# A change to a kernel

A Trainium2 kernel in raw Bass. Each change is traced through the code before it is run; then its result is given, and at the end why.

## The inputs

From the reference program:

~~~python
kernel_name = 'mk_gnn_preln_d4_gnn_r8_87cd6f'
~~~

The reference program's inputs, by name, type and shape:

~~~text
x: float32 [12500, 32]
src: int32 [200000]
dst: int32 [200000]
edge_attr_32: float32 [200000, 32]
edge_type_86: int32 [200000]
edge_weight: float32 [200000]
L0_gnn_W: float32 [32, 32]
L0_gnn_b: float32 [32]
L0_gnn_eps: float32 [1]
L1_gnn_weight: float32 [16, 32, 32]
L1_gnn_w_comp: float32 [86, 16]
L1_gnn_self_loop_weight: float32 [32, 32]
L1_gnn_A1_w: float32 [32, 32]
L1_gnn_A1_b: float32 [32]
L1_gnn_A2_w: float32 [32, 32]
L1_gnn_A2_b: float32 [32]
L1_gnn_rel_emb: float32 [86, 32]
L2_gnn_W: float32 [32, 32]
L2_gnn_b: float32 [32]
L3_gnn_W: float32 [32, 32]
L3_gnn_b: float32 [32]
~~~

## The kernel

This version passes the check below. Parts that the changes do not touch are left out, as marked.

~~~python
import concourse.bass as bass
from concourse import mybir
from contextlib import ExitStack
F32 = mybir.dt.float32
I32 = mybir.dt.int32
BF16 = mybir.dt.bfloat16
ALU = mybir.AluOpType
ACT = mybir.ActivationFunctionType
AX = mybir.AxisListType
P = 128
N_NODES, N_EDGES, D = 12500, 200000, 32
RELS, BASES = 86, 16
EPS = 1e-5
BLOCKS = -(-N_NODES // P)
LAST_NODES = N_NODES - (BLOCKS - 1) * P
TILES = -(-N_EDGES // P)
ROWCH = -(-TILES // P)
FULL_CH = TILES // P
TAIL_TILES = N_EDGES // P - FULL_CH * P
HALF = N_EDGES - (N_EDGES // P) * P
WB = 8
EXN = BLOCKS - 1
EXW = -(-BLOCKS // WB) - 1
EXTRAS = EXN + EXW
LOTS, HB = 4, 4
BODY = LOTS * HB
STEPS_N = -(-(EXN + TILES) // BODY) * BODY
STEPS_W = -(-(TILES + EXW) // BODY) * BODY
FIRST = (EXN, 0, EXN, EXN)
COLS = EXN + STEPS_W
XW = EXN + TILES
LAST_LOTS = -(-((TILES + EXW - 1) % BODY + 1) // HB)
C = tuple(n // BODY for n in (STEPS_W, STEPS_N, STEPS_W, STEPS_W))
BEFORE = tuple(sum(C[:l]) for l in range(5))
MAIN = (N_EDGES // P) // BODY
TAIL = STEPS_W - MAIN * BODY
P1_LOTS = -(-BLOCKS // 4)
FAR = float(1 << 20)
FEAT = BLOCKS * D
BANK = 512
GROUPS = -(-BLOCKS // 4)
BANKS = -(-FEAT // BANK)
BLOCKS_IN = BANK // D
MSG = D * BASES
ROW1 = MSG + D
PROD = MSG + 3 * D
WINW = -(-BLOCKS // WB)
ID0, ID = WINW * WB * D, 2 * WB
ORDER = (0, 1, 2, 0, 1)
PASSES = ((0, (0, 0, 0, 1)), (1, (1, 1, 2, 2)))
AHEAD = 2
YC = BASES + D
def gnn(nc, x_in, src, dst, edge_attr, etype, weight, W0, b0, eps0, W1, wcomp, wself, A1, A1b, A2, A2b,
        relemb, W2, b2, W3, b3, out):
    tableD = [nc.dram_tensor(f"table{l}", (BLOCKS * P, ROW1 if l == 1 else D), F32, kind="Internal").ap()
              for l in range(4)]
    selfD = nc.dram_tensor("self_loop_table", (BLOCKS * P, D), F32, kind="Internal").ap()
    rowsD = nc.dram_tensor("edge_rows", (ROWCH * P, 4 * P), F32, kind="Internal").ap()
    stepsD = nc.dram_tensor("step_rows", (STEPS_N, 2 * P), BF16, kind="Internal").ap()
    windowN = nc.dram_tensor("step_window_narrow", (STEPS_N, 1), I32, kind="Internal").ap()
    windowW = nc.dram_tensor("step_window_wide", (STEPS_W, 1), I32, kind="Internal").ap()
    attrD = nc.dram_tensor("attr_tail", (TAIL * P, D), F32, kind="Internal").ap()
    ctx = ExitStack()
    with ctx:
        ctx.enter_context(nc.allow_non_contiguous_dma("small weights and window offsets"))
        def sb(name, shape, dt=F32):
            return ctx.enter_context(nc.sbuf_tensor(name, shape, dt))
        def sem(name):
            return ctx.enter_context(nc.semaphore(name))
        def lotwise(name):
            return [sem(f"{name}_{h}") for h in range(LOTS)]
        def pairwise(name):
            return [sem(f"{name}_{p}") for p in range(LOTS // 2)]
        def pair(p, v):
            return v[:, 2 * p:2 * p + 2].rearrange("p h u f -> p (h u) f")
        x = sb("x", [P, BLOCKS, D])
        h = sb("h", [P, BLOCKS, D])
        t = sb("t", [P, BLOCKS, D])
        tT = sb("tT", [P, GROUPS * P])
        tabs = sb("tabs", [P, 4, COLS])
        DLOC, BLK, WGT, SRC = range(4)
        srcT = tabs[:, SRC, :].bitcast(I32)
        node = sb("node", [P, COLS], BF16)
        lastT = sb("last", [P, 2, COLS], BF16)
        lastrow = sb("lastrow", [P, LOTS, HB, 2, WB], BF16)
        selfv = sb("selfv", [P, WINW * WB])
        has_edge = sb("has_edge", [P, WINW * WB])
        selfi = sb("selfi", [P, WINW * WB], I32)
        selfidx = sb("selfidx", [P, 1], I32)
        selfrow = sb("selfrow", [P, D])
        RSRC, DST, RWGT, ETY = range(4)
        window = sb("window", [1, STEPS_N], I32)
        onehot = sb("onehot", [P, LOTS, HB, P])
        msg = sb("msg", [P, LOTS, HB, D])
        attr = sb("attr", [P, LOTS, HB, D])
        grow = sb("grow", [P, LOTS, HB, D])
        total = sb("total", [P, LOTS, HB, D])
        idx = sb("idx", [P, LOTS, HB], I32)
        iota_i = sb("iota_i", [P, P], I32)
        iota = sb("iota", [P, P])
        iotab = sb("iotab", [P, P], BF16)
        mask = sb("mask", [P, LOTS, HB, WB])
        wmask = sb("wmask", [P, LOTS, HB, WB])
        part_i = sb("part_i", [P, 1], I32)
        part = sb("part", [P, 1])
        part1 = sb("part1", [P, 1])
        thr = sb("thr", [P, EXTRAS])
        ident = sb("ident", [P, P])
        identb = sb("identb", [P, P], BF16)
        zeros = sb("zeros", [1, BANK])
        ones = sb("ones", [P, P])
        nat = sb("nat", [P, 2, P])
        wdiag = sb("wdiag", [P, 3, P])
        anat = sb("anat", [D, 2, 4, D])
        wq = sb("wq", [P, PROD])
        wparts = sb("wparts", [P, 2, PROD], BF16)
        biasrow = sb("biasrow", [1, 3, D])
        bias1 = sb("bias1", [P, 2 * D])
        relc = sb("relc", [P, YC])
        relparts = sb("relparts", [P, 3, YC], BF16)
        relrest = sb("relrest", [P, 2, YC])
        unused = sb("unused", [1, 4, LOTS, 4])
        opeps = sb("opeps", [P, 1])
        small = sb("small", [P, 6, BLOCKS])
        arena = sb("arena", [P, 19600])
        used = [0]
        def region(n, dt=F32):
            a = arena[:, used[0]:used[0] + n]
            used[0] += n
            return a if dt == F32 else a.bitcast(dt)
        raw = region(4 * ROWCH * P, I32).rearrange("p (a c e) -> p a c e", a=4, c=ROWCH)
        rows = region(ROWCH * 4 * P).rearrange("p (c a e) -> p c a e", c=ROWCH, a=4)
        rloc = region(ROWCH * P).rearrange("p (c e) -> p c e", c=ROWCH)
        wloc = region(ROWCH * P).rearrange("p (c e) -> p c e", c=ROWCH)
        rbf = region(ROWCH * P, BF16).rearrange("p (c a e) -> p c a e", c=ROWCH, a=2)
        xrow = region(4 * P).rearrange("p (a e) -> p a e", a=4)
        xattr = arena[:, 0:P * D]
        xloc = region(P)
        xbf = region(P, BF16).rearrange("p (a e) -> p a e", a=2)
        padbf = region(P, BF16)
        tcol = region(16)
        tcoli = region(16, I32)
        firstw = region(4 * ROWCH).rearrange("p (a c) -> p a c", a=4)
        firstwi = region(4 * ROWCH, I32).rearrange("p (a c) -> p a c", a=4)
        tmpi = arena[:, P * D:P * D + 2 * COLS].bitcast(I32).rearrange("p (a s) -> p a s", a=2)
        before = tT[:, 0:ROWCH * EXTRAS].rearrange("p (c w) -> p c w", c=ROWCH)
        wnat = tT[:, ROWCH * EXTRAS:ROWCH * EXTRAS + (BASES + 1) * D].rearrange("p (b o) -> p b o", b=BASES + 1)
        tflat = t[:, :, :].rearrange("p b f -> p (b f)")
        wrest, wsplit = tflat[:, 0:PROD], tflat[:, PROD:4 * PROD].bitcast(BF16)[:, 0:3 * PROD].rearrange(
            "p (a f) -> p a f", a=3)
        used[0] = 0
        wmsg = arena[:, P * D:P * D + BODY * WB * D].rearrange("p (h u w f) -> p h u w f", h=LOTS, u=HB, w=WB)
        onehotb = arena[:, P * D + BODY * WB * D:P * D + BODY * (WB * D + P // 2)].bitcast(BF16).rearrange(
            "p (h u n) -> p h u n", h=LOTS, u=HB)
        g1 = region(LOTS * HB * ROW1).rearrange("p (h u f) -> p h u f", h=LOTS, u=HB)
        prods = [v.rearrange("p (u o b) -> p u o b", u=HB, o=D) for v in (region(HB * MSG), tT[:, 0:HB * MSG])]
        rowb = region(LOTS * HB * P, BF16).rearrange("p (h u a e) -> p h u a e", h=LOTS, u=HB, a=2)
        nodeT = region(LOTS * HB * P).rearrange("p (h u e) -> p h u e", h=LOTS, u=HB)
        relT = region(LOTS * HB * P // 2, BF16).rearrange("p (h u e) -> p h u e", h=LOTS, u=HB)
        off = region(HB * 2 * P).rearrange("p (u a e) -> p u a e", u=HB, a=2)
        yc = region(LOTS * HB * YC).rearrange("p (h u f) -> p h u f", h=LOTS, u=HB)
        yprod = region(2 * HB * D).rearrange("p (u f) -> p u f", f=D)
        coef = region(LOTS * HB * BASES).rearrange("p (h u b) -> p h u b", h=LOTS, u=HB)
        score = region(LOTS * HB)
        att = region(LOTS * HB)
        away = region(HB * P).rearrange("p (u n) -> p u n", u=HB)
        assert used[0] <= 19600, used[0]
        trow = arena[:, 0:16 * ROW1].rearrange("p (r f) -> p r f", r=16)
        hparts = arena[:, 16 * ROW1:16 * ROW1 + BLOCKS * len(ORDER) * D // 2].bitcast(BF16).rearrange(
            "p (b a f) -> p b a f", b=BLOCKS, a=len(ORDER))
        partsT = tT[:, 0:6 * BANK].bitcast(BF16).rearrange("p (r b a n) -> p r b a n", r=6, b=4, a=2)
        y = t
        ps = ctx.enter_context(nc.psum_tensor("ps", [P, 8 * BANK], F32))
        acc = ps[:, 0:FEAT]
        W7 = 7 * BANK
        ps7 = ps[:, 7 * BANK:7 * BANK + HB * YC].rearrange("p (u f) -> p u f", u=HB)
        def parts_bank(g):
            at = (6 + g % 2) * BANK
            return ps[:, at:at + BANK].bitcast(BF16).rearrange("p (b a n) -> p b a n", b=4, a=2)
        def after(i, k, n, end):
            return None if end and k + n >= LOTS else (i + (k + n) // LOTS, (k + n) % LOTS)
        x_loaded = sem("x_loaded")
        loaded = sem("weights_loaded")
        ends_loaded = sem("edge_ends_loaded")
        kinds_loaded = sem("edge_kinds_loaded")
        rows_cast = sem("rows_cast")
        pads_set = sem("pads_set")
        consts = sem("consts_ready")
        ident_ready = sem("identity_ready")
        dve_chain = sem("dve_chain")
        wts_T = sem("weights_transposed")
        wts_ready = sem("weights_ready")
        rows_ready = sem("rows_ready")
        src_T = sem("sources_transposed")
        src_copied = sem("sources_copied")
        rows_out = sem("rows_written")
        before_ready = sem("before_ready")
        count_done = sem("extra_tiles_counted")
        extra_ready = sem("extra_tiles_ready")
        extra_rows = sem("extra_rows_gathered")
        extra_attr = sem("extra_attr_gathered")
        local_ready = sem("local_nodes_ready")
        xlocal_ready = sem("extra_local_ready")
        tabs_T = sem("tables_transposed")
        tabs_copied = sem("tables_copied")
        tabs_ready = sem("tables_ready")
# ... lines 207 to 260 left out
        def _(sp):
# ... lines 262 to 266 left out
            sp.dma_start(x[0:LAST_NODES, nb, :], x_in[nb * P:N_NODES, :]).then_inc(x_loaded, 16)
            def edge_rows(to, of, shift, there):
                sp.dma_start(to[:, 0:FULL_CH, :], of[shift:n_full + shift].rearrange("(c p e) -> p c e", p=P, e=P)
                             ).then_inc(there, 16)
                sp.dma_start(to[0:TAIL_TILES, FULL_CH, :],
                             of[n_full + shift:n_tail + shift].rearrange("(p e) -> p e", e=P)
                             ).then_inc(there, 16)
                sp.dma_start(to[TAIL_TILES:TAIL_TILES + 1, FULL_CH, 0:HALF - shift],
                             of[n_tail + shift:N_EDGES].rearrange("(a e) -> a e", a=1)).then_inc(there, 16)
            edge_rows(raw[:, 0], dst, 0, ends_loaded)
# ... lines 277 to 279 left out
            edge_rows(rows[:, :, RWGT, :], weight, 0, kinds_loaded)
            sp.dma_start(attrD[0:N_EDGES - MAIN * BODY * P, :], edge_attr[MAIN * BODY * P:N_EDGES, :]
                         ).then_inc(tail_ready, 16)
            at = N_EDGES - MAIN * BODY * P
            sp.dma_start(attrD[at:at + P - HALF, :], edge_attr[0:P - HALF, :]).then_inc(tail_ready, 16)
            x0 = at + P - HALF
            x1 = x0 + EXW * P
            sp.dma_start(attrD[x1:TAIL * P, :], edge_attr[0:TAIL * P - x1, :]).then_inc(tail_ready, 16)
            def put_table(l):
                for b in range(BANKS):
                    sp.wait_ge(h_ready, BANKS * l + b + 1)
                    w = slice(b * BLOCKS_IN, min((b + 1) * BLOCKS_IN, BLOCKS))
                    sp.dma_start(tableD[l].rearrange("(p b) f -> p b f", p=P)[:, w, :], h[:, w, :]
                                 ).then_inc(table_out[l], 16)
# ... lines 294 to 320 left out
            def put_windows(of):
                sp.dma_start(window[:, 0:of.shape[0]], of.rearrange("s a -> a s")).then_inc(window_loaded, 16)
# ... lines 323 to 326 left out
            with sp.Fori(0, MAIN) as i:
                for k in range(LOTS):
                    sp.wait_ge(row_used[k], i + 1)
                    sp.dma_start(attr[:, k], edge_attr[bass.ds(i * (BODY * P) + k * (HB * P), HB * P), :]
                                 .rearrange("(u p) f -> p u f", p=P)).then_inc(attr_loaded[k], 16)
            sp.wait_ge(tail_ready, 4 * 16)
            with sp.Fori(0, C[0] - MAIN) as i:
                for k in range(LOTS):
                    sp.wait_ge(row_used[k], i + (MAIN + 1))
                    sp.dma_start(attr[:, k], attrD[bass.ds(i * (BODY * P) + k * (HB * P), HB * P), :]
                                 .rearrange("(u p) f -> p u f", p=P)).then_inc(attr_loaded[k], 16)
            sp.wait_ge(h_ready, 2 * BANKS)
# ... lines 339 to 365 left out
        def _(pool):
# ... lines 367 to 370 left out
            pool.memset(x[:, BLOCKS - 1, :], 0.0).then_inc(pads_set, 1)
            pool.iota(iota_i[:, :], pattern=[[1, P]], base=0, channel_multiplier=0).then_inc(pads_set, 1)
            pool.iota(part_i[:, :], pattern=[[0, 1]], base=0, channel_multiplier=1).then_inc(pads_set, 1)
            pool.memset(ident[:, :], 0.0).then_inc(ident_ready, 1)
            pool.wait_ge(ident_ready, 1)
# ... lines 376 to 378 left out
            for j in range(4):
# ... lines 380 to 382 left out
                pool.dma_start(wdiag[q, 1, q], W2).then_inc(loaded, 16)
                pool.dma_start(wnat[q, 0:BASES, :], W1.rearrange("b i o -> i b o")).then_inc(loaded, 16)
                pool.dma_start(wnat[q, BASES, :], wself).then_inc(loaded, 16)
                pool.dma_start(anat[:, 0, j, :], A1).then_inc(loaded, 16)
                pool.dma_start(anat[:, 1, j, :], A2).then_inc(loaded, 16)
            pool.dma_start(bias1[:, 0:D], A1b.partition_broadcast(P)).then_inc(loaded, 16)
            pool.dma_start(bias1[:, D:], A2b.partition_broadcast(P)).then_inc(loaded, 16)
            for k, b in enumerate((b0, b2, b3)):
                pool.dma_start(biasrow[:, k, :], b.rearrange("(a f) -> a f", a=1)).then_inc(loaded, 16)
            pool.dma_start(relc[0:RELS, 0:BASES], wcomp).then_inc(loaded, 16)
            pool.dma_start(relc[0:RELS, BASES:YC], relemb).then_inc(loaded, 16)
            pool.dma_start(opeps[:, :], eps0.partition_broadcast(P)).then_inc(loaded, 16)
            pool.wait_ge(extra_ready, 1)
# ... lines 396 to 400 left out
            X = slice(0, EXW)
# ... lines 402 to 440 left out
        def _(act):
            tf, hf, xf = (v[:, :, :].rearrange("p b f -> p (b f)") for v in (t, h, x))
            def columns(b):
                return slice(b * BANK, min((b + 1) * BANK, FEAT))
            def square(l, b):
                act.wait_ge(centered, BANKS * l + b + 1)
                nc.scalar.activation(tf[:, columns(b)], hf[:, columns(b)], ACT.Square).then_inc(squared, 1)
            def norm(l, done):
                for b in range(done, BANKS):
                    square(l, b)
                act.wait_ge(var_ready, l + 1)
                nc.scalar.activation(small[:, 2], small[:, 1], ACT.Sqrt).then_inc(std_ready, 1)
# ... lines 453 to 464 left out
            def lot(l, i, k):
                nc.scalar.copy(idx[:, k, :], srcT[:, bass.ds(i * BODY + (FIRST[l] + k * HB), HB)]
                               ).then_inc(idx_ready[k], 1)
# ... lines 468 to 483 left out
            def transposes(q, b):
                w = min(BANK, GROUPS * P - b * BANK)
                rows_ = P if b < BANKS - 1 else 2 * D
                act.wait_ge(hT_done, BANKS * q + b + 1)
                nc.scalar.copy(tT[0:rows_, b * BANK:b * BANK + w], ps[0:rows_, b * BANK:b * BANK + w]
                               ).then_inc(hT_copied, 1)
            def linear(l, q):
                def sums(b):
                    nc.scalar.copy(tf[:, columns(b)], ps[:, columns(b)]).then_inc(t_ready, 1)
# ... lines 493 to 505 left out
            def next_lot(l, i, k, end):
                if end and l != 1 and k >= LAST_LOTS:
                    act.wait_ge(idx_ready[k], BEFORE[l + 1])
                    act.wait_ge(gathered[l][k], i * 64)
                else:
                    act.wait_ge(gathered[l][k], i * 64 + 64)
                if not end:
                    lot(l, i + 1, k)
                elif l < 3:
                    lot(l + 1, 0, k)
            def lots(l):
                with act.Fori(0, C[l] - 1) as i:
                    for k in range(LOTS):
                        next_lot(l, i, k, False)
                for k in range(LOTS):
                    next_lot(l, C[l] - 1, k, True)
# ... lines 522 to 524 left out
            def high(b):
                w = slice(b * BLOCKS_IN, min((b + 1) * BLOCKS_IN, BLOCKS))
                act.wait_ge(h_ready, BANKS + b + 1)
                for at in (0, 3):
                    last = nc.scalar.copy(hparts[:, w, at, :], h[:, w, :])
                last.then_inc(high_ready, 1)
            def middle(b):
                w = slice(b * BLOCKS_IN, min((b + 1) * BLOCKS_IN, BLOCKS))
                act.wait_ge(rest_ready, b + 1)
                for at in (1, 4):
                    last = nc.scalar.copy(hparts[:, w, at, :], t[:, w, :])
                last.then_inc(mid_ready, 1)
            def copy_parts(g):
                n = min(4, BLOCKS - 4 * g)
                act.wait_ge(partsT_done, g + 1)
                nc.scalar.copy(partsT[:, g % 6, 0:n], parts_bank(g)[:, 0:n]).then_inc(partsT_copied, 1)
# ... lines 541 to 545 left out
            for g in range(GROUPS):
                for b in range(4 * g, min(4 * g + 4, BLOCKS)):
                    act.wait_ge(p1_done, b + 1)
                    if b >= 16 and b % 4 == 0:
                        act.wait_ge(p1_out[b // 4 % LOTS], 16 * (b // 16))
                    at = (b % 3) * 2 * BANK
                    nc.scalar.copy(trow[:, b % 16, 0:MSG // 2], ps[:, at:at + MSG // 2]).then_inc(p1_copied, 1)
                if g + AHEAD < GROUPS:
# ... lines 554 to 557 left out
            def copy_yc(i, k):
                act.wait_ge(yc_done[k], i + 2)
                act.wait_ge(coef_ready[k // 2], i + 1)
                nc.scalar.copy(yc[:, k], ps7).then_inc(yc_copied, 1)
            def attention(i, p):
                act.wait_ge(score_ready[p], i + 1)
                w = slice(2 * p * HB, (2 * p + 2) * HB)
                nc.scalar.activation(att[:, w], score[:, w], ACT.Tanh, scale=float(D) ** -0.5).then_inc(att_ready[p], 1)
            def selector_distances(i, k):
                act.wait_ge(steps_loaded[k], i * 16 + 16)
                act.wait_ge(sel_ready[(k - 1) % LOTS], i + (1 if k == 0 else 2))
                nc.scalar.activation(off[:, :, :, :], rowb[:, k], ACT.Abs, scale=-1.0, bias=part[:, 0:1]
                                     ).then_inc(off_ready[k], 1)
            def selectors(i, k):
                act.wait_ge(off_ready[k], i + 1)
                act.wait_ge(yc_done[k], i + 1)
                nc.scalar.activation(nodeT[:, k], off[:, :, 0, :], ACT.Relu, scale=-1.0, bias=ones[:, 0:1]
                                     ).then_inc(node_sel_ready[k], 1)
                nc.scalar.activation(relT[:, k], off[:, :, 1, :], ACT.Relu, scale=-1.0, bias=ones[:, 0:1]
                                     ).then_inc(sel_ready[k], 1)
            def self_lot(i):
                nc.scalar.copy(selfidx[:, :], selfi[:, bass.ds(i, 1)]).then_inc(self_idx_ready, 1)
            def self_loop(i):
                act.wait_ge(self_gathered, i * 16 + 16)
                nc.scalar.activation(h[:, bass.ds(i, 1), :], selfrow[:, :].unsqueeze(1), ACT.Identity,
                                     scale=has_edge[:, bass.ds(i, 1)]).then_inc(self_used, 1)
                self_lot(i + 1)
            def body1(i, end):
                for k in range(LOTS):
                    ahead = [after(i, k, n, end) for n in range(5)]
                    if k == 0:
                        next_lot(1, i, 0, end)
                    if k + 1 < LOTS:
                        next_lot(1, i, k + 1, end)
                    for u in range(HB):
                        last = nc.scalar.activation(away[:, u, :], iota[:, :], ACT.Abs, scale=-1.0,
                                                    bias=tabs[:, DLOC, bass.ds(i * BODY + (k * HB + u), 1)])
                    last.then_inc(away_ready[k], 1)
                    if ahead[4]:
                        selector_distances(*ahead[4])
                    act.wait_ge(away_ready[k], i + 1)
                    act.wait_ge(mm_done[k], i + (BEFORE[1] + 1))
                    nc.scalar.activation(onehot[:, k], away[:, :, :], ACT.Relu, scale=-1.0, bias=ones[:, 0:1]
                                         ).then_inc(onehot_ready[k], 1)
                    if ahead[4]:
                        selectors(*ahead[4])
                    if k % 2 == 1 and ahead[1]:
                        attention(ahead[1][0], ahead[1][1] // 2)
                    if ahead[3]:
                        copy_yc(*ahead[3])
                    act.wait_ge(onehot_ready[k], i + 1)
# ... lines 609 to 623 left out
            lots(2)
            linear(2, 1)
            lots(3)
            linear(3, 2)
        @block.vector
        def _(dve):
            chain = [0]
            def step(ins):
                chain[0] += 1
                ins.then_inc(dve_chain, 1)
                dve.wait_ge(dve_chain, chain[0])
            tt, ts, cp = nc.vector.tensor_tensor, nc.vector.tensor_scalar, nc.vector.tensor_copy
            nc.vector.memset(nat[:, :, :], 0.0).then_inc(consts, 1)
            nc.vector.memset(wdiag[:, 1, :], 0.0).then_inc(consts, 1)
            nc.vector.memset(relc[:, :], 0.0).then_inc(consts, 1)
            nc.vector.memset(zeros[:, :], 0.0).then_inc(consts, 1)
            nc.vector.memset(ones[:, :], 1.0).then_inc(consts, 1)
            nc.vector.memset(padbf[:, 0:P], FAR).then_inc(consts, 1)
            nc.vector.memset(padbf[:, P:2 * P], 0.0).then_inc(consts, 1)
            nc.vector.memset(tcoli[:, 6:7], 0).then_inc(consts, 1)
            nc.vector.memset(tabs[:, WGT:, XW + EXW:COLS], 0.0)
            nc.vector.memset(tabs[:, BLK, XW + EXW:COLS], FAR)
            nc.vector.memset(tabs[:, DLOC, XW:STEPS_N], FAR)
            free = [s[k] for s in (row_used, msg_ready, mm_done, sel_ready, yc_done) for k in range(LOTS)] + coef_ready + [yc_copied]
            for n, s in enumerate(free):
                nc.vector.memset(msg[:, 0, 0, n:n + 1], 0.0).then_inc(s, 1)
            nc.vector.memset(msg[:, 0, 1, 0:1], 0.0).then_inc(self_idx_ready, BEFORE[1])
            nc.vector.memset(msg[:, 0, 1, 1:2], 0.0).then_inc(self_used, BEFORE[1] + 1)
            dve.wait_ge(pads_set, 6)
            cp(iota[:, :], iota_i[:, :])
            step(cp(part[:, :], part_i[:, :]))
            cp(iotab[:, :], iota_i[:, :])
            nc.vector.tensor_scalar_add(part1[:, :], part[:, :], 1.0)
            ts(thr[:, 0:EXW], iota[:, 0:EXW], 1.0, float(WB * P), ALU.add, ALU.mult)
            step(ts(thr[:, EXW:EXTRAS], iota[:, 0:EXN], 1.0, float(P), ALU.add, ALU.mult))
            tf, hf, xf = (v[:, :, :].rearrange("p b f -> p (b f)") for v in (t, h, x))
            def columns(b):
                return slice(b * BANK, min((b + 1) * BANK, FEAT))
            def norm(l, residual):
                total_, var, std, r, a, b_ = (small[:, k] for k in range(6))
                stt = nc.vector.scalar_tensor_tensor
                def of(b):
                    w = slice(b * BLOCKS_IN, min((b + 1) * BLOCKS_IN, BLOCKS))
                    return w, lambda v: v[:, w].unsqueeze(2).to_broadcast([P, w.stop - w.start, D])
                for turn in range(BANKS + 3):
                    b = turn - 3
                    if b >= 0:
                        w, wide = of(b)
                        dve.wait_ge(squared, BANKS * l + b + 1)
                        last = nc.vector.reduce_sum(var[:, w], t[:, w, :], AX.X)
                    b = turn - 2
                    if 0 <= b < BANKS:
                        w, wide = of(b)
                        dve.wait_ge(mean_ready, BANKS * l + b + 1)
                        stt(h[:, w, :], wide(total_), -1.0 / D, x[:, w, :], ALU.mult, ALU.add).then_inc(centered, 1)
                    b = turn - 1
                    if 0 <= b < BANKS:
                        w, wide = of(b)
                        dve.wait_ge(added, BANKS * l + b + 1)
                        nc.vector.reduce_sum(total_[:, w], x[:, w, :], AX.X).then_inc(mean_ready, 1)
                    if turn < BANKS:
                        residual(turn).then_inc(added, 1)
# ... lines 686 to 688 left out
                step(nc.vector.reciprocal(r, std))
                step(tt(a, r, r, ALU.mult))
                step(tt(b_, a, var, ALU.mult))
                step(ts(a, b_, -0.5, 1.5, ALU.mult, ALU.add))
                step(tt(b_, a, r, ALU.mult))
                dve.wait_ge(centered, BANKS * (l + 1))
                for b in range(BANKS):
# ... lines 696 to 704 left out
            dI, nI, sI = (raw[:, a] for a in range(3))
            tt(wloc[:, :, :], dI, nI, ALU.not_equal)
            nc.vector.tensor_single_scalar(firstwi[:, 0, :], dI[:, :, 0], 7, ALU.arith_shift_right)
            step(nc.vector.tensor_single_scalar(firstwi[:, 2, :], dI[:, :, 0], 7 + WB.bit_length() - 1,
                                                ALU.arith_shift_right))
            step(nc.vector.tensor_single_scalar(nI, sI, P - 1, ALU.bitwise_and))
# ... lines 711 to 717 left out
            X = slice(0, EXTRAS)
            step(cp(tcol[X, 0:1], ps[X, 7 * BANK:7 * BANK + 1]))
            cp(tcoli[X, 0:1], tcol[X, 0:1])
            nc.vector.tensor_single_scalar(tcoli[X, 1:2], tcol[X, 0:1], 2.0, ALU.mult)
# ... lines 722 to 724 left out
            ts(tcol[X, 2:3], part[X, :], float(EXW), None, ALU.is_ge)
            ts(tcol[X, 3:4], part[X, :], float(P - P * WB), float(P * (1 - EXW) - P * WB), ALU.mult, ALU.add)
            step(nc.vector.tensor_single_scalar(tcol[X, 4:5], part1[X, :], float(P * WB), ALU.mult))
            step(tt(tcol[X, 3:4], tcol[X, 3:4], tcol[X, 2:3], ALU.mult))
            step(tt(tcol[X, 5:6], tcol[X, 3:4], tcol[X, 4:5], ALU.add))
            nc.vector.tensor_single_scalar(tcoli[X, 5:6], tcol[X, 5:6], float(D) / P, ALU.mult)
            dve.wait_ge(rows_ready, 1)
            for a, blocks, to in ((0, 1, rloc), (2, WB, wloc)):
                nc.vector.tensor_single_scalar(firstw[:, a + 1, :], firstw[:, a, :], float(blocks * P), ALU.mult)
                step(nc.vector.tensor_single_scalar(firstwi[:, a + 1, :], firstw[:, a, :], float(blocks * D), ALU.mult))
                tt(to[:, :, :], rows[:, :, DST, :], firstw[:, a + 1, :].unsqueeze(2).to_broadcast([P, ROWCH, P]),
                   ALU.subtract)
            cp(rbf[:, :, 0, :], rloc[:, :, :]).then_inc(local_ready, 1)
# ... lines 738 to 744 left out
            step(nc.vector.tensor_scalar_add(opeps[:, :], opeps[:, :], 1.0))
            cp(wq[:, 0:MSG].rearrange("p (o b) -> p o b", o=D), wnat[:, 0:BASES, :].rearrange("p b o -> p o b"))
            cp(wq[:, MSG + D:MSG + 2 * D], wnat[:, BASES, :])
            of = relc[:, :]
            for k in range(3):
                step(cp(relparts[:, k, :], of))
                if k < 2:
                    step(tt(relrest[:, k, :], of, relparts[:, k, :], ALU.subtract))
                    of = relrest[:, k, :]
            dve.wait_ge(wts_T, 1)
            cp(wdiag[:, 0, :], ps[:, W7:W7 + P])
            cp(wdiag[:, 2, :], ps[:, W7 + P:W7 + 2 * P])
            cp(identb[:, :], ident[:, :])
            cp(wq[:, MSG:MSG + D], ps[:, W7 + 2 * P:W7 + 2 * P + D])
            cp(wq[:, MSG + 2 * D:PROD], ps[:, W7 + 2 * P + D:W7 + 2 * P + 2 * D]).then_inc(wts_ready, 1)
            dve.wait_ge(extra_rows, 16)
            step(tt(tcol[X, 6:7], xrow[X, DST, 0:1], tcol[X, 5:6], ALU.is_ge))
            step(nc.vector.tensor_single_scalar(tcol[X, 6:7], tcol[X, 6:7], FAR, ALU.mult))
            step(tt(tcol[X, 7:8], tcol[X, 6:7], tcol[X, 5:6], ALU.subtract))
            step(ts(xloc[X, :], xrow[X, DST, :], tcol[X, 7:8], None, ALU.add))
            cp(xbf[X, 0, :], xloc[X, :])
            cp(xbf[X, 1, :], xrow[X, ETY, :]).then_inc(xlocal_ready, 1)
            dve.wait_ge(wts_ready, 1)
            step(cp(wsplit[:, 0, :], wq[:, :]))
            step(tt(wrest, wq[:, :], wsplit[:, 0, :], ALU.subtract))
            step(cp(wsplit[:, 1, :], wrest))
            step(tt(wsplit[:, 2, :], wrest, wsplit[:, 1, :], ALU.subtract))
            for k, (_, of) in enumerate(PASSES):
                for j in range(4):
                    q = slice(j * D, (j + 1) * D)
                    last = cp(wparts[q, k, :], wsplit[q, of[j], :])
            step(last)
            dve.wait_ge(tabs_copied, ROWCH + 1)
            extra = (slice(0, EXN), slice(XW, COLS))
            for e in extra:
                last = cp(tmpi[:, 0, e], tabs[:, SRC, e])
            step(last)
            for e in extra:
                last = single(srcT[:, e], tmpi[:, 0, e], 1, ALU.arith_shift_right)
            last.then_inc(tabs_ready, 1)
            step(single(tmpi[:, 1, :], tmpi[:, 0, :], 1, ALU.bitwise_and))
            dve.wait_ge(tabs_ready, 2)
            step(nc.vector.scalar_tensor_tensor(tmpi[:, 0, :], srcT, 1.0, tmpi[:, 1, :], ALU.add, ALU.mult))
            step(single(tmpi[:, 1, :], tmpi[:, 0, :], 7, ALU.arith_shift_right))
            step(cp(lastT[:, 0, :], tmpi[:, 1, :]))
            step(single(tmpi[:, 1, :], tmpi[:, 0, :], P - 1, ALU.bitwise_and))
            step(cp(lastT[:, 1, :], tmpi[:, 1, :]))
            W = slice(EXN, COLS)
            step(cp(tmpi[:, 0, W], tabs[:, BLK, W]))
            step(single(tmpi[:, 1, W], tmpi[:, 0, W], P - 1, ALU.bitwise_and))
            step(cp(node[:, W], tmpi[:, 1, W]))
            step(single(tmpi[:, 1, W], tmpi[:, 0, W], 7, ALU.arith_shift_right))
            step(cp(tabs[:, BLK, W], tmpi[:, 1, W]))
            def masks(l, i, k):
                dve.wait_ge(mm_done[k], i + (BEFORE[l] + 1))
                tt(mask[:, k], iota[:, 0:WB].unsqueeze(1).to_broadcast([P, HB, WB]), per_edge(BLK, i, k), ALU.is_equal
                   ).then_inc(masked[k], 1)
            def onehots(i, k, to):
                tt(to[:, k], iotab[:, :].unsqueeze(1).to_broadcast([P, HB, P]),
                   node[:, bass.ds(i * BODY + (EXN + k * HB), HB)].unsqueeze(2).to_broadcast([P, HB, P]), ALU.is_equal)
            def per_edge(v, i, k):
                return tabs[:, v, bass.ds(i * BODY + (EXN + k * HB), HB)].unsqueeze(2).to_broadcast([P, HB, WB])
            def spread(k, rows_, factors):
                tt(wmsg[:, k], rows_[:, k].unsqueeze(2).to_broadcast([P, HB, WB, D]),
                   factors[:, k].unsqueeze(3).to_broadcast([P, HB, WB, D]), ALU.mult).then_inc(msg_ready[k], 1)
            def wide_layer(l, body):
                with dve.Fori(0, C[l] - 1) as i:
                    body(i, LOTS)
                body(C[l] - 1, LAST_LOTS)
                for n, k in enumerate(range(LAST_LOTS, LOTS)):
                    for m, s in enumerate((masked, msg_ready, mm_done) + ((row_used,) if l == 0 else ())):
                        nc.vector.memset(unused[:, l, n, m:m + 1], 0.0).then_inc(s[k], 1)
            def body0(i, lots_):
                for k in range(lots_):
                    masks(0, i, k)
                    dve.wait_ge(gathered[0][k], i * 64 + 64)
                    dve.wait_ge(attr_loaded[k], i * 16 + 16)
                    tt(total[:, k], grow[:, k], attr[:, k], ALU.add).then_inc(row_used[k], 1)
                    onehots(i, k, onehot)
                    onehots(i, k, onehotb)
                    dve.wait_ge(masked[k], i + 1)
                    for a in range(2):
                        tt(lastrow[:, k, :, a, :], mask[:, k],
                           lastT[:, a, bass.ds(i * BODY + (EXN + k * HB), HB)].unsqueeze(2).to_broadcast([P, HB, WB]),
                           ALU.mult)
                    dve.wait_ge(row_used[k], i + 2)
                    for u in range(HB):
                        last = nc.vector.scalar_tensor_tensor(
                            wmsg[:, k, u], total[:, k, u].unsqueeze(1).to_broadcast([P, WB, D]), 0.0,
                            mask[:, k, u].unsqueeze(2).to_broadcast([P, WB, D]), ALU.max, ALU.mult)
                    last.then_inc(msg_ready[k], 1)
            wide_layer(0, body0)
            def linear_residual(q, relu):
                def add(b):
                    w = columns(b)
                    dve.wait_ge(lin_done, BANKS * q + b + 1)
                    if relu:
                        return nc.vector.scalar_tensor_tensor(xf[:, w], ps[:, w], 0.0, xf[:, w], ALU.max, ALU.add)
                    return tt(xf[:, w], ps[:, w], xf[:, w], ALU.add)
                return add
            def scattered(l):
                for k in range(LOTS):
                    dve.wait_ge(mm_done[k], BEFORE[l + 1] + 1)
            scattered(0)
            parts_ = ps[:, ID0:ID0 + WINW * ID].rearrange("p (w a b) -> p a w b", a=2, b=WB)
            by_window = lambda v: v[:, :].rearrange("p (w b) -> p w b", b=WB)
            step(cp(by_window(selfv), parts_[:, 1]))
            step(nc.vector.scalar_tensor_tensor(by_window(selfv), parts_[:, 0], float(P), by_window(selfv),
# ... lines 853 to 861 left out
            def rest(b):
                w = slice(b * BLOCKS_IN, min((b + 1) * BLOCKS_IN, BLOCKS))
                dve.wait_ge(high_ready, b + 1)
                tt(r1[:, w, :], h[:, w, :], hparts[:, w, 0, :], ALU.subtract).then_inc(rest_ready, 1)
            def low(b):
                w = slice(b * BLOCKS_IN, min((b + 1) * BLOCKS_IN, BLOCKS))
                dve.wait_ge(mid_ready, b + 1)
                tt(hparts[:, w, 2, :], r1[:, w, :], hparts[:, w, 1, :], ALU.subtract).then_inc(parts_ready, 1)
            r1 = t
            for b in range(2):
                rest(b)
                low(b)
            for g in range(GROUPS):
                for b in range(4 * g, min(4 * g + 4, BLOCKS)):
                    at = (b % 3) * 2 * BANK + BANK
                    dve.wait_ge(p1_done, b + 1)
                    if b >= 16 and b % 4 == 0:
                        dve.wait_ge(p1_out[b // 4 % LOTS], 16 * (b // 16))
                    cp(trow[:, b % 16, MSG // 2:MSG], ps[:, at:at + MSG // 2])
                    at += MSG // 2
                    tt(trow[:, b % 16, MSG:ROW1], ps[:, at:at + D], bias1[:, 0:D], ALU.add)
                    cp(h[:, b, :], ps[:, at + D:at + 2 * D])
                    tt(yf[:, b * D:(b + 1) * D], ps[:, at + 2 * D:at + 3 * D], bias1[:, D:2 * D], ALU.add
                       ).then_inc(p1_biased, 1)
                b = g // 4 + 2
                if b < BANKS and g % 4 < 2:
                    (rest, low)[g % 4](b)
            def score_terms(i, p, first=False):
                for k in (2 * p, 2 * p + 1):
                    dve.wait_ge(gathered[1][k], i * 64 + 64)
                dve.wait_ge(yc_copied, i * LOTS + (2 * p + 3))
                if not first:
                    dve.wait_ge(score_ready[1 - p], i + p)
                tt(yprod[:, :, :], pair(p, g1)[:, :, MSG:ROW1], pair(p, yc)[:, :, BASES:YC], ALU.mult
                   ).then_inc(yprod_ready[p], 1)
            def score_sum(i, p):
                dve.wait_ge(yprod_ready[p], i + 1)
                nc.vector.reduce_sum(score[:, 2 * p * HB:(2 * p + 2) * HB], yprod[:, :, :], AX.X
                                     ).then_inc(score_ready[p], 1)
            def coefficients(i, p):
                dve.wait_ge(att_ready[p], i + 1)
                w = slice(2 * p * HB, (2 * p + 2) * HB)
                nc.vector.scalar_tensor_tensor(pair(p, coef), att[:, w].unsqueeze(2).to_broadcast([P, 2 * HB, BASES]),
                                               0.0, pair(p, yc)[:, :, 0:BASES], ALU.max, ALU.mult
                                               ).then_inc(coef_ready[p], 1)
            def products(i, k):
                dve.wait_ge(msg_ready[(k - 2) % LOTS], i + (BEFORE[1] + (1 if k < 2 else 2)))
                tt(prods[k % 2][:, :, :, :], g1[:, k, :, 0:MSG].rearrange("p u (o b) -> p u o b", o=D),
                   coef[:, k].unsqueeze(2).to_broadcast([P, HB, D, BASES]), ALU.mult).then_inc(row_used[k], 1)
            def messages(i, k):
                dve.wait_ge(row_used[k], i + (BEFORE[1] + 2))
                dve.wait_ge(mm_done[k], i + (BEFORE[1] + 1))
                nc.vector.reduce_sum(msg[:, k], prods[k % 2][:, :, :, :], AX.X).then_inc(msg_ready[k], 1)
            def body1(i, end):
                for k in (0, 2):
                    ahead = after(i, k, 2, end)
                    if ahead:
                        ahead = (ahead[0], ahead[1] // 2)
                    dve.wait_ge(coef_ready[k // 2], i + 2)
                    products(i, k)
                    products(i, k + 1)
                    if ahead:
                        score_terms(*ahead)
                        score_sum(*ahead)
                    messages(i, k)
                    if ahead:
                        coefficients(*ahead)
                    messages(i, k + 1)
            score_terms(0, 0, first=True)
            score_sum(0, 0)
            coefficients(0, 0)
            with dve.Fori(0, C[1] - 1) as i:
                body1(i, False)
            body1(C[1] - 1, True)
            scattered(1)
            dve.wait_ge(self_used, BEFORE[1] + 1 + BLOCKS)
            def add_self(b):
                w = columns(b)
                step(tt(hf[:, w], acc[:, w], hf[:, w], ALU.add))
                return nc.vector.scalar_tensor_tensor(xf[:, w], hf[:, w], 0.0, xf[:, w], ALU.max, ALU.add)
            norm(2, add_self)
            def body2(i, lots_):
                for k in range(lots_):
                    masks(2, i, k)
                    onehots(i, k, onehot)
                    dve.wait_ge(masked[k], i + (C[0] + 1))
                    tt(wmask[:, k], mask[:, k], per_edge(WGT, i, k), ALU.mult).then_inc(weighted[k], 1)
                    dve.wait_ge(gathered[2][k], i * 64 + 64)
                    dve.wait_ge(weighted[k], i + 1)
                    spread(k, grow, wmask)
            wide_layer(2, body2)
            norm(3, linear_residual(1, True))
            def body3(i, lots_):
                for k in range(lots_):
                    masks(3, i, k)
                    onehots(i, k, onehot)
                    dve.wait_ge(gathered[3][k], i * 64 + 64)
                    dve.wait_ge(masked[k], i + (C[0] + C[2] + 1))
                    spread(k, grow, mask)
            wide_layer(3, body3)
            last_add = linear_residual(2, False)
            for b in range(BANKS):
                last_add(b).then_inc(added, 1)
        @block.tensor
        def _(pe):
            mm = nc.tensor.matmul
# ... lines 968 to 970 left out
            for c in range(ROWCH):
                last = mm(ps[0:EXTRAS, 7 * BANK:7 * BANK + 1], before[:, c, :], ones[:, 0:1], start=(c == 0),
                          stop=(c == ROWCH - 1))
            last.then_inc(count_done, 1)
# ... lines 975 to 980 left out
            pe.wait_ge(loaded, 36 * 16)
            nc.tensor.transpose(ps[:, W7:W7 + P], nat[:, 0, :], ident[:, :])
            nc.tensor.transpose(ps[:, W7 + P:W7 + 2 * P], nat[:, 1, :], ident[:, :])
            nc.tensor.transpose(ps[:, W7 + 2 * P:W7 + 2 * P + D], anat[:, 0].rearrange("o r i -> o (r i)"), ident[0:D, 0:D])
            nc.tensor.transpose(ps[:, W7 + 2 * P + D:W7 + 2 * P + 2 * D], anat[:, 1].rearrange("o r i -> o (r i)"),
                                ident[0:D, 0:D]).then_inc(wts_T, 1)
            pe.wait_ge(src_copied, 1)
            pe.wait_ge(local_ready, 2)
            pe.wait_ge(kinds_loaded, 6 * 16)
            for c in range(ROWCH + 1):
# ... lines 991 to 997 left out
                else:
                    of = ((DLOC, rloc[0:n, c, :]), (BLK, wloc[0:n, c, :]), (WGT, rows[0:n, c, RWGT, :]))
                for a, v in of:
                    at = (c % 7) * BANK + a * P
                    last = nc.tensor.transpose(ps[:, at:at + n], v, ident[0:n, 0:n])
                last.then_inc(tabs_T, 1)
# ... lines 1004 to 1006 left out
            def clear():
                for b in range(BANKS):
                    mm(ps[:, b * BANK:(b + 1) * BANK], zeros[0:1, 0:P], zeros[0:1, :], start=True, stop=True,
                       skip_group_check=True)
            def windows(i, n):
                _, w = nc.values_load_multi_w_load_instructions(
                    window[0:1, bass.ds(i * BODY, n)], engines=(mybir.EngineType.PE,), min_val=0,
                    max_val=(BLOCKS - 1) * D, skip_runtime_bounds_check_because="windows of nodes below N_NODES")
                return w
            def scatter(l, i, k, w, of):
                pe.wait_ge(msg_ready[k], i + (BEFORE[l] + 2))
                for u in range(HB):
                    rhs = of[:, k, u] if l == 1 else of[:, k, u].rearrange("p w f -> p (w f)")
                    last = mm(ps[:, bass.ds(w[u], rhs.shape[-1])], onehot[:, k, u, :], rhs, start=False, stop=True,
                              skip_group_check=True)
                    if l == 0:
                        last = mm(ps[:, bass.ds((w[u] >> (WB * D // ID).bit_length() - 1) + ID0, ID)],
                                  onehotb[:, k, u, :], lastrow[:, k, u].rearrange("p a b -> p (a b)"),
                                  start=False, stop=True, skip_group_check=True)
                last.then_inc(mm_done[k], 1)
            def scatters(l):
                with pe.Fori(0, C[l] - 1) as i:
                    w = windows(i, BODY)
                    for k in range(LOTS):
                        scatter(l, i, k, w[k * HB:], wmsg)
                w = windows(C[l] - 1, LAST_LOTS * HB)
                for k in range(LAST_LOTS):
                    scatter(l, C[l] - 1, k, w[k * HB:], wmsg)
            def transposes(of, b):
                for g in range(4 * b, min(4 * b + 4, GROUPS)):
                    n = min(P, FEAT - g * P)
                    last = nc.tensor.transpose(ps[0:n, g * P:(g + 1) * P], of[:, g * P:g * P + n], ident[:, :])
                last.then_inc(hT_done, 1)
            tf, hf = (v[:, :, :].rearrange("p b f -> p (b f)") for v in (t, h))
            def linear(q, w, bias):
                for turn in range(BANKS + 1):
# ... lines 1043 to 1046 left out
                    if b < 0:
                        continue
                    n = min(BANK, FEAT - b * BANK)
                    pe.wait_ge(hT_copied, BANKS * q + b + 1)
                    mm(ps[:, b * BANK:b * BANK + n], ones[0:1, :], biasrow[:, bias, :].unsqueeze(1).to_broadcast([1, n // D, D]), start=True, stop=False,
                       skip_group_check=True)
                    for g in range(4 * b, min(4 * b + 4, GROUPS)):
                        m = min(P, FEAT - g * P)
                        last = mm(ps[:, g * P:g * P + m], tT[0:m, g * P:(g + 1) * P], wdiag[0:m, w, 0:m],
                                  start=False, stop=True, skip_group_check=True)
# ... lines 1057 to 1060 left out
            def transpose_parts(g):
                four = range(4 * g, min(4 * g + 4, BLOCKS))
                pe.wait_ge(parts_ready, four[-1] // BLOCKS_IN + 1)
                for b in four:
                    for k, (first, _) in enumerate(PASSES):
                        last = nc.tensor.transpose(parts_bank(g)[:, b % 4, k, :],
                                                   hparts[:, b, first:first + 4, :].rearrange("p a f -> p (a f)"),
                                                   identb[:, :])
                last.then_inc(partsT_done, 1)
            for g in range(AHEAD):
                transpose_parts(g)
            for g in range(GROUPS):
                pe.wait_ge(partsT_copied, g + 1)
                for b in range(4 * g, min(4 * g + 4, BLOCKS)):
                    if b >= 3:
                        pe.wait_ge(p1_copied, b - 2)
                        pe.wait_ge(p1_biased, b - 2)
                    at = (b % 3) * 2 * BANK
                    for k in range(2):
                        lhsT = partsT[:, g % 6, b % 4, k, :]
                        mm(ps[:, at:at + MSG // 2], lhsT, wparts[:, k, 0:MSG // 2], start=(k == 0), stop=(k == 1))
                        last = mm(ps[:, at + BANK:at + BANK + PROD - MSG // 2], lhsT, wparts[:, k, MSG // 2:],
                                  start=(k == 0), stop=(k == 1))
                    last.then_inc(p1_done, 1)
# ... lines 1085 to 1089 left out
            def edge_terms(i, k, w, n):
                pe.wait_ge(node_sel_ready[k], i + 1)
                pe.wait_ge(sel_ready[k], i + 2)
                pe.wait_ge(yc_copied, n)
                for u in range(HB):
                    for part_ in range(3):
                        mm(ps7[:, u, :], relT[:, k, u, :], relparts[:, part_, :], start=(part_ == 0), stop=False,
                           skip_group_check=True)
                    last = mm(ps7[:, u, BASES:YC], nodeT[:, k, u, :], yf[:, bass.ds(w[u], D)], start=False, stop=True,
                              skip_group_check=True)
                last.then_inc(yc_done[k], 1)
            yf = tf
            def body1(i, end):
                w = windows(i, BODY if end else BODY + LOTS * HB)
                for k in range(LOTS):
                    if after(i, k, LOTS, end):
                        edge_terms(*after(i, k, LOTS, end), w[(k + LOTS) * HB:], i * LOTS + (k + LOTS + 1))
                    pe.wait_ge(onehot_ready[k], i + 1)
                    scatter(1, i, k, w[k * HB:], msg)
# ... lines 1109 to 1124 left out
_INS = ['x', 'src', 'dst', 'edge_attr_32', 'edge_type_86', 'edge_weight', 'L0_gnn_W', 'L0_gnn_b', 'L0_gnn_eps',
        'L1_gnn_weight', 'L1_gnn_w_comp', 'L1_gnn_self_loop_weight', 'L1_gnn_A1_w', 'L1_gnn_A1_b', 'L1_gnn_A2_w',
        'L1_gnn_A2_b', 'L1_gnn_rel_emb', 'L2_gnn_W', 'L2_gnn_b', 'L3_gnn_W', 'L3_gnn_b']
def kernel(**inputs):
# ... lines 1129 to 1134 left out
    for name in _INS:
        a = _np.ascontiguousarray(inputs[name])
        arrays[f"in_{name}"] = a
        args.append(nc.dram_tensor(f"in_{name}", a.shape, _mybir.dt.from_np(a.dtype), kind="ExternalInput").ap())
    out = nc.dram_tensor("out_nodes", (N_NODES, D), F32, kind="ExternalOutput").ap()
# ... lines 1140 to 1143 left out
~~~

## The check

Each version is built for the chip and then run in the instruction-level simulator with its race detector on. The run must end, and the outputs must be finite and agree with the reference within bounds. A version can fail by a data race, a semaphore race, a deadlock, NaN or inf, wrong values, a read of memory that it has not written, or a refusal by the build. The simulator fills memory that was never written with NaN and refuses most reads of bytes that still belong to an earlier tile.

## Change 1, to the kernel above

~~~diff
--- before.py
+++ after.py
@@ -98,9 +98,6 @@
         idx = sb("idx", [P, LOTS, HB], I32)
         iota_i = sb("iota_i", [P, P], I32)
         iota = sb("iota", [P, P])
-        iotab = sb("iotab", [P, P], BF16)
-        mask = sb("mask", [P, LOTS, HB, WB])
-        wmask = sb("wmask", [P, LOTS, HB, WB])
         part_i = sb("part_i", [P, 1], I32)
         part = sb("part", [P, 1])
         part1 = sb("part1", [P, 1])
@@ -160,7 +157,6 @@
         off = region(HB * 2 * P).rearrange("p (u a e) -> p u a e", u=HB, a=2)
         yc = region(LOTS * HB * YC).rearrange("p (h u f) -> p h u f", h=LOTS, u=HB)
         yprod = region(2 * HB * D).rearrange("p (u f) -> p u f", f=D)
-        coef = region(LOTS * HB * BASES).rearrange("p (h u b) -> p h u b", h=LOTS, u=HB)
         score = region(LOTS * HB)
         att = region(LOTS * HB)
         away = region(HB * P).rearrange("p (u n) -> p u n", u=HB)
@@ -173,6 +169,11 @@
         ps = ctx.enter_context(nc.psum_tensor("ps", [P, 8 * BANK], F32))
         acc = ps[:, 0:FEAT]
         W7 = 7 * BANK
+        mask, wmask = (ps[:, W7 + a * BODY * WB:W7 + (a + 1) * BODY * WB].rearrange("p (h u w) -> p h u w", h=LOTS, u=HB)
+                       for a in range(2))
+        iota_ps = ps[:, W7 + BANK - P:W7 + BANK]
+        C6 = FEAT + 2 * D
+        coef = ps[:, C6:C6 + BODY * BASES].rearrange("p (h u b) -> p h u b", h=LOTS, u=HB)
         ps7 = ps[:, 7 * BANK:7 * BANK + HB * YC].rearrange("p (u f) -> p u f", u=HB)
         def parts_bank(g):
             at = (6 + g % 2) * BANK
@@ -651,8 +652,8 @@
             nc.vector.memset(msg[:, 0, 1, 1:2], 0.0).then_inc(self_used, BEFORE[1] + 1)
             dve.wait_ge(pads_set, 6)
             cp(iota[:, :], iota_i[:, :])
+            cp(iota_ps, iota_i[:, :])
             step(cp(part[:, :], part_i[:, :]))
-            cp(iotab[:, :], iota_i[:, :])
             nc.vector.tensor_scalar_add(part1[:, :], part[:, :], 1.0)
             ts(thr[:, 0:EXW], iota[:, 0:EXW], 1.0, float(WB * P), ALU.add, ALU.mult)
             step(ts(thr[:, EXW:EXTRAS], iota[:, 0:EXN], 1.0, float(P), ALU.add, ALU.mult))
@@ -797,10 +798,10 @@
             step(cp(tabs[:, BLK, W], tmpi[:, 1, W]))
             def masks(l, i, k):
                 dve.wait_ge(mm_done[k], i + (BEFORE[l] + 1))
-                tt(mask[:, k], iota[:, 0:WB].unsqueeze(1).to_broadcast([P, HB, WB]), per_edge(BLK, i, k), ALU.is_equal
+                tt(mask[:, k], iota_ps[:, 0:WB].unsqueeze(1).to_broadcast([P, HB, WB]), per_edge(BLK, i, k), ALU.is_equal
                    ).then_inc(masked[k], 1)
             def onehots(i, k, to):
-                tt(to[:, k], iotab[:, :].unsqueeze(1).to_broadcast([P, HB, P]),
+                tt(to[:, k], iota_ps.unsqueeze(1).to_broadcast([P, HB, P]),
                    node[:, bass.ds(i * BODY + (EXN + k * HB), HB)].unsqueeze(2).to_broadcast([P, HB, P]), ALU.is_equal)
             def per_edge(v, i, k):
                 return tabs[:, v, bass.ds(i * BODY + (EXN + k * HB), HB)].unsqueeze(2).to_broadcast([P, HB, WB])
@@ -934,6 +935,7 @@
                 body1(i, False)
             body1(C[1] - 1, True)
             scattered(1)
+            step(cp(iota_ps, iota[:, :]))
             dve.wait_ge(self_used, BEFORE[1] + 1 + BLOCKS)
             def add_self(b):
                 w = columns(b)
~~~

### Trace

1. The hunks in order.
 - Hunk 1 removes the SBUF tensors `iotab`, `mask` and `wmask`.
 - Hunk 2 removes the arena region of `coef`, so `score`, `att` and `away` move down by 256 columns.
 - Hunk 3 defines `mask`, `wmask`, `iota_ps` and `coef` as views of `ps` (PSUM banks 6 and 7).
 - Hunk 4 writes `iota_ps` at the start and drops the write of `iotab`.
 - Hunk 5 makes `masks` and `onehots` read `iota_ps`.
 - Hunk 6 writes `iota_ps` again after `scattered(1)`.
 - No semaphore and no wait on another engine changes.

2. Numbers. BLOCKS = 98, FEAT = 3136, BANKS = 7, BODY = 16, YC = 48, WINW = 13. TILES = 1563, STEPS_N = 1664, STEPS_W = 1584, so C = (99, 104, 99, 99) and BEFORE[1] = 99. Bank 6 is columns 3072..3583 and bank 7 is 3584..4095. `mask` is 3584..3711, `wmask` 3712..3839, `iota_ps` 3968..4095. C6 = 3200, so `coef` is 3200..3455, in bank 6. `acc` ends at 3135, so it also has 64 columns in bank 6. All views stay inside the tensor, and no new view crosses a bank.

3. Are the new operands legal? VectorE may take one tensor input from PSUM, per the Trainium skill's PSUM page, and its writes there must be 4 bytes wide. `masks` takes `iota_ps` and `per_edge` (SBUF). `onehots` takes `iota_ps` and `node` (SBUF). The `lastrow` product takes `mask` and `lastT`. The layer 0 message takes `total` and `mask`. `wmask` is made from `mask` and `tabs`. `spread` takes `grow` and one PSUM factor. `products` takes `g1` and `coef`. `coefficients` reads `att` and `yc` in SBUF and writes `coef`. Every instruction has one PSUM input at most, every PSUM output is F32, and no printed GpSimd or DMA line names the moved buffers. This closes.

4. Does `iota_ps` survive from its first write to layer 0? `cp(iota_ps, iota_i[:, :])` stands before a `step`, after `pads_set` reaches 6, and its source comes from the pool `iota`. Bank 7 is then used by the count matmul (column 3584) and by the weight transposes, `W7` to `W7 + 2 * P + 2 * D` = 3584..3903. Both stop below 3968. The table transposes use `(c % 7) * BANK`, banks 0..6. A `start` clears bits, not data. The source transposes are partly left out, so their columns cannot be checked. On the printed lines the data survives.

5. Is bank 7 shared between engines during layers 0, 2 and 3? DVE reads and writes `mask`, `wmask` and `iota_ps` there. In layer 0, PE writes windows of 256 columns up to 3327 and the identity parts 3328..3535, all in banks 0..6. In layers 2 and 3 `scatter` stays below 3328. `clear` covers `range(BANKS)`, banks 0..6. The transposes for the linear steps reach GROUPS * P = 3200, again bank 6 at most. No collision in bank 7 there.

6. Is `iota_ps` destroyed in layer 1? `parts_bank(g)` for odd g fills all 512 words of bank 7, so yes. The new `step(cp(iota_ps, iota[:, :]))` repairs it before `norm(2, ...)` and `body2`. Ahead of it, `scattered(1)` waits on `mm_done[k]` for every lot to 204, after which PE has finished its edge terms. The ACT reads of `ps7` are behind the `yc_copied` waits in `score_terms`. `iota` itself stays in SBUF unchanged. This closes.

7. `coef` in bank 6: what does PE do to that bank while layer 1 runs? `scatter(1, ...)` writes `ps[:, bass.ds(w[u], 32)]`. The upper value of `w` is `(BLOCKS - 1) * D` = 3104. Blocks 96 and 97 have w = 3072 and 3104, both in bank 6. FIRST[1] = 0, so layer 1 takes the 97 extra tiles first. For narrow extras the code forms 128 * (part - 11): at part 108 that is 12416, and times D / P it is 3104. With those tiles in order, step 95 (i = 5, k = 3, u = 3) writes at 3072 and step 96 (i = 6, k = 0, u = 0) at 3104. The ordinary tiles of the last blocks would reach bank 6 again near i = 103. Columns 3072..3135 do not overlap `coef`, so bytes are not mixed, but the bank and all four quadrants are the same.

8. Does a wait separate them? Trace i = 5, pair k = 2 on DVE: `messages(5, 2)`, `coefficients(6, 0)`, `messages(5, 3)`. The last raises `msg_ready[3]` to 1 + 99 + 6 = 106, which is what `scatter(1, 5, 3, ...)` waits for: 5 + 99 + 2 = 106. DVE then enters `body1(6)`: `dve.wait_ge(coef_ready[0], 8)` is met by its own `coefficients(6, 0)`, and `products(6, 0)` waits for `msg_ready[2]` >= 99 + 6 + 1 = 106, also its own. It reads `coef[:, 0]` in bank 6. Nothing in that path waits for `mm_done[3]` of trip 5, so the PE write at 3072 and this DVE read are unordered.

9. The next pair behaves the same way. `messages(6, 0)` waits `mm_done[0]` >= 106, which covers PE only through the scatter of trip 5, lot 0. After it raises `msg_ready[0]`, PE may run `scatter(1, 6, 0, ...)` at 3104. DVE goes straight to `coefficients(6, 1)`, held only by `att_ready[1]`, and writes `coef` lots 2 and 3 in bank 6. The first trip (i = 0) writes blocks 1..16, columns 32..543, banks 0 and 1, and is harmless. A middle trip such as i = 50 lies in lower blocks too.

10. Was the earlier code exposed? `coef` was in SBUF, and layer 1 kept PE in banks 0..6 for sums while bank 7 was handed over by `yc_done` and `yc_copied`. The exposure is new. The PSUM page of the Trainium skill says that a TensorE write and a VectorE read or write in one bank and quadrant collide even at disjoint columns, and that ordering must be by bank, not by address.

11. Does `clear()` before layer 1 wipe `coef`? It writes all of bank 6. Its place relative to the first edge terms is left out. If it comes first, `coefficients(0, 0)` is behind it through `yc_done`, `yc_copied`, `score_ready` and `att_ready`. The question stays open and is not needed.

12. Space: SBUF shrinks, and the arena's end falls. No refusal is visible. No semaphore count changes, so deadlock and semaphore races find no cause, and values would be right wherever the accesses do not collide. The fault met first is the unordered PE and DVE access to PSUM bank 6 in layer 1, at trips 5 and 6 and again near the end. The forecast is a data race of the bank conflict kind.

Verdict before the run: it fails with a data race (chance of passing: 12 in 100).

### Result

The version failed with a data race.

~~~text
PsumBankConflict: PSUM bank conflict (core 0): PE WRITE(ps) and the earlier DVE READ(ps) both use PSUM bank 6, partitions 0-31, and nothing orders them: the earlier instruction is DVE instruction #4666 and engine PE is only synchronized with DVE instructions through #4664.
Prior Instruction I-3172 : DVE TensorTensor wait:S[msg_ready_3]>=R[DVE_tmp_3167] out=[dt.float32@tT_set:[[3200, 128], [1, 2048]]] in=[dt.float32@arena_set+2176:[[19600, 128], [544, 4], [1, 512]], dt.float32@ps_set+3264:[[4096, 128], [16, 4], [0, 32], [1, 16]]] op=AluOpType.mult  update:S[gathered_used_1]++1
Current Instruction I-5606 :  PE Matmult out=[dt.float32@ps_set:R[PE_tmp_5604][[4096, 128], [1, 32]]] in=[dt.float32@msg_set+480:[[512, 128], [1, 32]], dt.float32@onehot_set+1920:[[2048, 128], [1, 128]]] start_tensor_calc=False stop_tensor_calc=True tile_size=(128, 128) tile_position=(0, 0)  update:S[scatter_done_3]++1
~~~

## Trying a fix

Step 8 found it. The prior read is `products(6, 1)`: `ps_set+3264` is 3200 + 64, `coef` lot 1. The matmul reads `msg_set+480` and `onehot_set+1920`, lot 3, u = 3: step 95 at 3072. The repair tried here moves `coef` out of PSUM, because PE uses all eight banks in layer 1.

~~~diff
--- before.py
+++ after.py
@@ -158,4 +158,5 @@
         yc = region(LOTS * HB * YC).rearrange("p (h u f) -> p h u f", h=LOTS, u=HB)
         yprod = region(2 * HB * D).rearrange("p (u f) -> p u f", f=D)
+        coef = region(LOTS * HB * BASES).rearrange("p (h u b) -> p h u b", h=LOTS, u=HB)
         score = region(LOTS * HB)
         att = region(LOTS * HB)
@@ -173,6 +174,4 @@
                        for a in range(2))
         iota_ps = ps[:, W7 + BANK - P:W7 + BANK]
-        C6 = FEAT + 2 * D
-        coef = ps[:, C6:C6 + BODY * BASES].rearrange("p (h u b) -> p h u b", h=LOTS, u=HB)
         ps7 = ps[:, 7 * BANK:7 * BANK + HB * YC].rearrange("p (u f) -> p u f", u=HB)
         def parts_bank(g):
~~~

With `coef` back in its arena region, DVE touches no bank 6 columns for it, and the arena has the total that built before. `mask`, `wmask` and `iota_ps` stay in bank 7, where the printed PE writes are ordered by `wts_T`, `parts_ready`, `mm_done` and `yc_copied`. The remaining risk is a left-out line, such as the source transposes, that overwrites `iota_ps` before layer 0 or uses bank 7 unordered. That risk looks small. Chance of passing: 87 in 100.

The patched version passed the check.

The passing run shows no engine conflict, wrong value or build refusal in the simulator on these inputs; the patched version was not run on a chip. The patch cures the fault and gives up the move of `coef`, 256 arena columns, while `mask`, `wmask` and `iota_ps` stay in bank 7. The move out of PSUM is one cure and not the only possible one: `coef` could stay in PSUM if waits ordered each of its accesses against the accesses of the other engines to its bank. The forecast's four semaphores do not order the first copy into `iota_ps` before the count matmul; that order rests on left-out lines.

## Why change 1 failed

The rule that decides the case is in the message and in the Trainium skill's PSUM page: two engines may not use one bank and quadrant unordered, even at disjoint columns. Before the change `coef` lay in SBUF, so its accesses needed no order against PE's sums in bank 6; `mm_done` had to protect `msg` and `onehot`, not `coef`. A chip is harmed whenever the two overlap in time: the page measured `PSUM_COLLISION`, status 1004 and wrong reads.

The trace in hindsight. The forecast was right, by the real cause. Steps 7 and 8 decided it, and they hold. Step 8 named `coef[:, 0]`; the message names the neighbouring read of `coef[:, 1]`, behind the same release. One side remark is inexact: step 12 says that no semaphore count changes, but the `step(...)` added in hunk 6 raises `dve_chain` once more and waits for that count. That wait is met by DVE's own copy, so the forecast stands. The patched version keeps `mask`, `wmask` and `iota_ps` in bank 7, so its pass supports steps 3 to 6 for them in the simulator. The source transposes in step 4 and the `clear()` order in step 11 rested on left-out lines; the second no longer matters with `coef` back in SBUF. Step 9's write of `coef` beside the window at 3104 is a further pair of the same fault, and the patched version does not have it.

To carry over. When an SBUF buffer moves into unused columns of a PSUM bank, list every access of another engine that can reach that bank in the same quadrants, ScalarE's as well as matmul windows, including rare register-held ones, and check that each is ordered against the buffer's reads and writes. Disjoint columns do not separate two engines in one bank and quadrant.
